# Attention scores: bank assignment of the four query tiles, the causal-mask matmuls and their semaphore counts

A Trainium2 kernel in raw Bass, reviewed for correctness before it was run.

## The reference

~~~python
import numpy as np
import jax
import jax.numpy as jnp
def _softmax(x, axis=-1):
    return jax.nn.softmax(x, axis=axis)
def _gelu(x):
    return jax.nn.gelu(x, approximate=True)
def _silu(x):
    return jax.nn.silu(x)
def _sigmoid(x):
    return jax.nn.sigmoid(x)
def _layernorm(x, axis=-1, eps=1e-05):
    m = jnp.mean(x, axis=axis, keepdims=True)
    v = jnp.var(x, axis=axis, keepdims=True)
    return (x - m) / jnp.sqrt(v + eps)
def _scatter_add(tgt, idx, src, axis=0):
    return tgt.at[idx].add(src)
def _segment_sum(src, seg, n):
    return jax.ops.segment_sum(src, seg, n)
kernel_name = 'mk_macaron_d1_jaxref_r8_08ded8'
def setup_inputs(seed: int=0):
    np.random.seed(seed)
    _w = jnp.asarray
    def _L0_attn_setup():
        import jax, jax.numpy as jnp
        import numpy as np
        B, SQ, HIDDEN = (2, 256, 256)
        HEADS, GROUPS, KVC = (16, 4, 128)
        HPG = HEADS // GROUPS
        LAYER_INDEX = 1
        SCALE = KVC ** (-0.5)
        key = jax.random.key(seed)
        k1, k2, k3, k4 = jax.random.split(key, 4)
        return {'x': jax.random.normal(k1, (B, SQ, HIDDEN), jnp.float32), 'w_q': jax.random.normal(k2, (HIDDEN, HEADS * KVC), jnp.float32) * 0.02, 'w_kv': jax.random.normal(k3, (HIDDEN, 2 * GROUPS * KVC), jnp.float32) * 0.02, 'w_dense': jax.random.normal(k4, (HEADS * KVC, HIDDEN), jnp.float32) * 0.02}
    _L0_attn_in = _L0_attn_setup()
    def _L0_ffn_setup():
        import jax, jax.numpy as jnp
        import numpy as np
        MIN_EXPERTS = 2
        NEG_INF = -1000000000.0
        def _l2norm(x, axis):
            return x / jnp.maximum(jnp.linalg.norm(x, axis=axis, keepdims=True), 1e-12)
        def _ste(x):
            return x + jax.lax.stop_gradient((x > 0).astype(x.dtype) - x)
        def _forward(hidden_states, sim_matrix, gates, q_proj, k_proj, v_proj, o_proj):
            B, T, C = hidden_states.shape
            E = gates.shape[0]
            H = q_proj.shape[-1]
            x = hidden_states.reshape(B * T, C)
            logits = _l2norm(x, -1) @ _l2norm(sim_matrix, 0) - jax.nn.sigmoid(gates)
            gated = jax.nn.relu(logits)
            mask = _ste(gated)
            inactive = jnp.sum(mask, axis=1) == 0
            fb_idx = jax.lax.top_k(logits, MIN_EXPERTS)[1]
            fb_mask = jnp.max(jax.nn.one_hot(fb_idx, E, dtype=mask.dtype), axis=1)
            mask = jnp.where(inactive[:, None] & (fb_mask > 0), jnp.ones_like(mask), mask)
            masked_logits = jnp.where(mask > 0, gated, jnp.full_like(gated, NEG_INF))
            probs = jax.nn.softmax(masked_logits, axis=-1)
            w = probs * (mask > 0)
            def mix(proj):
                pe = jnp.einsum('nc,ech->neh', x, proj)
                return jnp.einsum('ne,neh->nh', w, pe).reshape(B, T, H)
            q, k, v = (mix(q_proj), mix(k_proj), mix(v_proj))
            scale = 1.0 / jnp.sqrt(jnp.asarray(H, dtype=q.dtype))
            scores = jnp.einsum('bqh,bkh->bqk', q, k) * scale
            causal = jnp.tril(jnp.ones((T, T), dtype=bool))
            scores = jnp.where(causal[None], scores, jnp.full_like(scores, NEG_INF))
            attn = jax.nn.softmax(scores, axis=-1)
            ao = jnp.einsum('bqk,bkh->bqh', attn, v).reshape(B * T, H)
            wa = jnp.einsum('ne,nh->enh', w, ao)
            out = jnp.einsum('enh,ehc->nc', wa, o_proj)
            return out.reshape(B, T, C)
        key = jax.random.key(seed)
        ks = jax.random.split(key, 6)
        B, T, C, H, E = (4, 256, 256, 128, 16)
        xavier_qkv = float(np.sqrt(2.0 / (C + H)))
        return {'hidden_states': jax.random.normal(ks[0], (B, T, C), dtype=jnp.float32), 'sim_matrix': jax.random.normal(ks[1], (C, E), dtype=jnp.float32), 'gates': jnp.full((E,), -6.0, dtype=jnp.float32), 'q_proj': jax.random.normal(ks[2], (E, C, H), dtype=jnp.float32) * xavier_qkv, 'k_proj': jax.random.normal(ks[3], (E, C, H), dtype=jnp.float32) * xavier_qkv, 'v_proj': jax.random.normal(ks[4], (E, C, H), dtype=jnp.float32) * xavier_qkv, 'o_proj': jax.random.normal(ks[5], (E, H, C), dtype=jnp.float32) * xavier_qkv}
    _L0_ffn_in = _L0_ffn_setup()
    _d = {'L0_attn_x': _L0_attn_in['x'], 'L0_attn_w_q': _L0_attn_in['w_q'], 'L0_attn_w_kv': _L0_attn_in['w_kv'], 'L0_attn_w_dense': _L0_attn_in['w_dense'], 'L0_ffn_sim_matrix': _L0_ffn_in['sim_matrix'], 'L0_ffn_gates': _L0_ffn_in['gates'], 'L0_ffn_q_proj': _L0_ffn_in['q_proj'], 'L0_ffn_k_proj': _L0_ffn_in['k_proj'], 'L0_ffn_v_proj': _L0_ffn_in['v_proj'], 'L0_ffn_o_proj': _L0_ffn_in['o_proj']}
    _x0 = _d['L0_attn_x']
    _d['L0_attn_x'] = jax.random.normal(jax.random.fold_in(jax.random.key(seed), 1), (8, 512, 256), dtype=_x0.dtype)
    del _x0
    return _d
def reference(L0_attn_x, L0_attn_w_q, L0_attn_w_kv, L0_attn_w_dense, L0_ffn_sim_matrix, L0_ffn_gates, L0_ffn_q_proj, L0_ffn_k_proj, L0_ffn_v_proj, L0_ffn_o_proj):
    def _L0_attn_ref(x, w_q, w_kv, w_dense):
        import jax, jax.numpy as jnp
        import numpy as np
        B, SQ, HIDDEN = (2, 256, 256)
        HEADS, GROUPS, KVC = (16, 4, 128)
        HPG = HEADS // GROUPS
        LAYER_INDEX = 1
        SCALE = KVC ** (-0.5)
        b, sq, _ = x.shape
        sk = sq
        q = jnp.einsum('bsh,he->bse', x, w_q).reshape(b, sq, GROUPS, HPG, KVC)
        kv = jnp.einsum('bsh,he->bse', x, w_kv)
        k, v = jnp.split(kv, 2, axis=-1)
        k = k.reshape(b, sk, GROUPS, KVC)
        v = v.reshape(b, sk, GROUPS, KVC)
        scores = jnp.einsum('bqgpd,bkgd->bgqpk', q, k) * (SCALE / LAYER_INDEX)
        scores = scores.astype(jnp.float32) * LAYER_INDEX
        causal = jnp.arange(sq)[:, None] >= jnp.arange(sk)[None, :]
        scores = jnp.where(causal[None, None, :, None, :], scores, -jnp.inf)
        probs = jax.nn.softmax(scores, axis=-1).astype(x.dtype)
        ctx = jnp.einsum('bgqpk,bkgd->bqgpd', probs, v).reshape(b, sq, HEADS * KVC)
        return jnp.einsum('bse,eh->bsh', ctx, w_dense)
    def _L0_ffn_ref(hidden_states, sim_matrix, gates, q_proj, k_proj, v_proj, o_proj):
        import jax, jax.numpy as jnp
        import numpy as np
        MIN_EXPERTS = 2
        NEG_INF = -1000000000.0
        def _l2norm(x, axis):
            return x / jnp.maximum(jnp.linalg.norm(x, axis=axis, keepdims=True), 1e-12)
        def _ste(x):
            return x + jax.lax.stop_gradient((x > 0).astype(x.dtype) - x)
        def _forward(hidden_states, sim_matrix, gates, q_proj, k_proj, v_proj, o_proj):
            B, T, C = hidden_states.shape
            E = gates.shape[0]
            H = q_proj.shape[-1]
            x = hidden_states.reshape(B * T, C)
            logits = _l2norm(x, -1) @ _l2norm(sim_matrix, 0) - jax.nn.sigmoid(gates)
            gated = jax.nn.relu(logits)
            mask = _ste(gated)
            inactive = jnp.sum(mask, axis=1) == 0
            fb_idx = jax.lax.top_k(logits, MIN_EXPERTS)[1]
            fb_mask = jnp.max(jax.nn.one_hot(fb_idx, E, dtype=mask.dtype), axis=1)
            mask = jnp.where(inactive[:, None] & (fb_mask > 0), jnp.ones_like(mask), mask)
            masked_logits = jnp.where(mask > 0, gated, jnp.full_like(gated, NEG_INF))
            probs = jax.nn.softmax(masked_logits, axis=-1)
            w = probs * (mask > 0)
            def mix(proj):
                pe = jnp.einsum('nc,ech->neh', x, proj)
                return jnp.einsum('ne,neh->nh', w, pe).reshape(B, T, H)
            q, k, v = (mix(q_proj), mix(k_proj), mix(v_proj))
            scale = 1.0 / jnp.sqrt(jnp.asarray(H, dtype=q.dtype))
            scores = jnp.einsum('bqh,bkh->bqk', q, k) * scale
            causal = jnp.tril(jnp.ones((T, T), dtype=bool))
            scores = jnp.where(causal[None], scores, jnp.full_like(scores, NEG_INF))
            attn = jax.nn.softmax(scores, axis=-1)
            ao = jnp.einsum('bqk,bkh->bqh', attn, v).reshape(B * T, H)
            wa = jnp.einsum('ne,nh->enh', w, ao)
            out = jnp.einsum('enh,ehc->nc', wa, o_proj)
            return out.reshape(B, T, C)
        return _forward(hidden_states, sim_matrix, gates, q_proj, k_proj, v_proj, o_proj)
    x = L0_attn_x
    x = x + 0.5 * _L0_ffn_ref(_layernorm(x, axis=-1), L0_ffn_sim_matrix, L0_ffn_gates, L0_ffn_q_proj, L0_ffn_k_proj, L0_ffn_v_proj, L0_ffn_o_proj)
    x = x + _L0_attn_ref(_layernorm(x, axis=-1), L0_attn_w_q, L0_attn_w_kv, L0_attn_w_dense)
    x = x + 0.5 * _L0_ffn_ref(_layernorm(x, axis=-1), L0_ffn_sim_matrix, L0_ffn_gates, L0_ffn_q_proj, L0_ffn_k_proj, L0_ffn_v_proj, L0_ffn_o_proj)
    return x
_drawn_inputs = setup_inputs
def setup_inputs(seed=0):
    import zlib
    import numpy as np
    out = dict(_drawn_inputs(seed))
    spreads = {'L0_ffn_gates': (-6.0, 0.6)}
    factors = {'L0_attn_w_q': 8.0,
     'L0_ffn_sim_matrix': 3.716,
     'L0_ffn_q_proj': 8.0,
     'L0_ffn_k_proj': 8.0,
     'L0_ffn_v_proj': 3.191,
     'L0_ffn_o_proj': 3.233}
    for name, (base, spread) in spreads.items():
        noise = np.random.default_rng([zlib.crc32(name.encode()), seed]).standard_normal(out[name].shape)
        drawn = base * np.exp(spread * noise) if base else spread * noise
        out[name] = jnp.asarray(drawn.astype(out[name].dtype))
    for name, factor in factors.items():
        out[name] = (out[name] * factor).astype(out[name].dtype)
    return out
~~~

## The kernel before

This version passed the check below.

Parts that the change does not touch are left out, as marked.

~~~python
from contextlib import ExitStack
import concourse.bass as bass
from concourse import mybir
ALU = mybir.AluOpType
ACT = mybir.ActivationFunctionType
AX = mybir.AxisListType
F32 = mybir.dt.float32
F32R = mybir.dt.float32r
BF16 = mybir.dt.bfloat16
F16 = mybir.dt.float16
P = 128
B, SEQ, C = 8, 512, 256
CK = C // P
QT = SEQ // P
TILES = B * QT
E, H = 16, 128
HEADS, GROUPS, D = 16, 4, 128
PER = HEADS // GROUPS
LN_EPS = 1e-5
NORM_MIN = 1e-12
SCALE = float(H) ** -0.5
MASKED = -1e30
QKV = 3 * H
OG = E // 2
RING = 4
STAGE_MIX, MIX_IN_FLIGHT = 10, 4
STAGE_OUT, OUT_IN_FLIGHT = 4, 2
AHEAD = 3
ON_POOL = (5, 9, 13)
# ... lines 30 to 34 left out
def settle(eng):
    eng.nop(nofuse=True)
def tile_of(x, T):
    if isinstance(T, int):
# ... lines 39 to 42 left out
class Constants:
    def __init__(self, nc, ctx, m):
        def sb(n, shape):
            return ctx.enter_context(nc.sbuf_tensor(n, shape, F32))
        def sem(n):
            return ctx.enter_context(nc.semaphore(n))
        self.m = m
        self.sim = sb("sim", [P, CK, E])
        self.sq = sb("sim_sq", [P, CK, E])
        self.norm = sb("sim_norm", [P, E])
        self.rnorm = sb("sim_rnorm", [P, E])
        self.simn = sb("sim_unit", [P, CK, E])
        self.gate = sb("gate_rows", [P, E])
        self.loaded, self.filled, self.squared = sem("const_loaded"), sem("const_filled"), sem("sim_squared")
        self.summed, self.copied, self.clamped = sem("sim_summed"), sem("sim_copied"), sem("sim_clamped")
        self.powered, self.unit = sem("sim_powered"), sem("sim_unit_ready")
        self.hi, self.lo = sem("sim_hi_ready"), sem("sim_lo_ready")
        self.gexp, self.gsum = sem("gate_exp_ready"), sem("gate_sum_ready")
    def load(self, sp, sim_matrix, gates):
        sp.dma_start(self.sim[:], sim_matrix.rearrange("(k p) e -> p k e", p=P)).then_inc(self.loaded, 16)
        sp.dma_start(self.gate[:], gates.partition_broadcast(P)).then_inc(self.loaded, 16)
    def fill(self, pool, ones):
        m, filled = self.m, self.filled
        pool.memset(ones, 1.0).then_inc(filled, 1)
        pool.memset(m.power[:], -0.5).then_inc(filled, 1)
        pool.memset(m.ident[:], 0.0).then_inc(filled, 1)
        pool.memset(m.ident_bf[:], 0.0).then_inc(filled, 1)
        pool.memset(m.mask[:], 0.0).then_inc(filled, 1)
        pool.iota(m.rank_i[:], pattern=[[-1, E]], base=E, channel_multiplier=0).then_inc(filled, 1)
        pool.wait_ge(filled, 6)
        for ident in (m.ident, m.ident_bf):
            pool.affine_select(out=ident[:], in_=ident[:], compare_op=ALU.not_equal, fill=1.0, base=0,
                               pattern=[[-1, P]], channel_multiplier=1).then_inc(filled, 1)
        pool.affine_select(out=m.mask[:], in_=m.mask[:], compare_op=ALU.is_ge, fill=MASKED, base=0,
                           pattern=[[-1, P]], channel_multiplier=1).then_inc(filled, 1)
        pool.tensor_scalar(m.rank[:], m.rank_i[:], 1.0 / 64, None, ALU.mult).then_inc(filled, 1)
        pool.wait_ge(filled, 10)
    def inverse_norm(self, pool):
        pool.wait_ge(self.copied, 1)
        pool.tensor_scalar(self.norm[:], self.norm[:], NORM_MIN ** 2, None, ALU.max).then_inc(self.clamped, 1)
        pool.wait_ge(self.clamped, 1)
        pool.tensor_tensor(self.rnorm[:], self.norm[:], self.m.power[:, 0:E], ALU.pow).then_inc(self.powered, 1)
    def sums(self, pe, sums, ones):
        pe.wait_ge(self.filled, 1)
        pe.wait_ge(self.squared, 1)
        for k in range(CK):
            last = pe.matmul(sums, ones, self.sq[:, k], start=(k == 0), stop=(k == CK - 1))
        last.then_inc(self.summed, 1)
    def squares(self, dve):
        dve.wait_ge(self.loaded, 32)
        dve.tensor_tensor(self.sq[:], self.sim[:], self.sim[:], ALU.mult).then_inc(self.squared, 1)
    def sigmoids(self, dve):
        dve.wait_ge(self.gexp, 1)
        dve.tensor_scalar(self.gate[:], self.gate[:], 1.0, None, ALU.add).then_inc(self.gsum, 1)
# ... lines 97 to 125 left out
def mix_bank(T, e):
    return (e if not inside(T, 2) else e + e // 2) % RING
def out_bank(T, g):
    return (g if not inside(T, 0) else 3 * g + 2) % RING
def lo_of(n):
    if n in ON_POOL:
        return "pool", ON_POOL.index(n) + 1
    return "dve", n + 1 - sum(i < n for i in ON_POOL)
def ffn(nc, m, name, const, sim_matrix, gates, q_proj, k_proj, v_proj, o_proj, x_in, out):
    with ExitStack() as ctx:
        def sb(n, shape, dt=F32):
            return ctx.enter_context(nc.sbuf_tensor(f"{name}_{n}", shape, dt))
        def ps(n):
            return ctx.enter_context(nc.psum_tensor(f"{name}_{n}", [P, 512], F32))
        def sem(n):
            return ctx.enter_context(nc.semaphore(f"{name}_{n}"))
# ... lines 142 to 193 left out
        tr = ps("transposes")
        sc = ps("scores")
        pt = ps("probs_av")
        if const:
            x_first, x_rest = [sem(f"x_first{i}") for i in range(3)], sem("x_rest")
        mix_loaded, out_loaded = m.mix_loaded, m.out_loaded
        w_hi, w_lo, w_lo_pool = m.w_hi, m.w_lo, m.w_lo_pool
        nth = 0 if const else 1
        stats_done, mv_done, var_done, rstd_done = sem("stats"), sem("mv"), sem("var_eps"), sem("rstd")
        y_done, ss_done, ss_min_done, rn_done = sem("y"), sem("y_ss"), sem("y_ss_min"), sem("y_rn")
# ... lines 204 to 209 left out
        qk_tr, qk_hi, qk_lo = sem("qk_tr"), sem("qk_hi"), sem("qk_lo")
        scores_ready, smax_done, sbias_done, exp_done = sem("scores_rdy"), sem("smax"), sem("sbias"), sem("exp")
        p_rsum_done = sem("p_rsum")
        pt_tr, pt_hi, pt_lo, av_ready = sem("pt_tr"), sem("pt_hi"), sem("pt_lo"), sem("av_rdy")
# ... lines 214 to 218 left out
        def staged(eng, n):
            if n < E:
                rounds = nth * E // MIX_IN_FLIGHT + n // MIX_IN_FLIGHT + 1
                eng.wait_ge(mix_loaded[n % MIX_IN_FLIGHT], 48 * rounds)
            else:
                rounds = nth * OG // OUT_IN_FLIGHT + (n - E) // OUT_IN_FLIGHT + 1
                eng.wait_ge(out_loaded[(n - E) % OUT_IN_FLIGHT], 16 * rounds)
        def hi_done(eng, n):
            eng.wait_ge(w_hi, nth * (E + OG) + n + 1)
        def split_done(eng, n):
            where, count = lo_of(n)
            if where == "pool":
                eng.wait_ge(w_lo_pool, nth * len(ON_POOL) + count)
            else:
                eng.wait_ge(w_lo, nth * (E + OG - len(ON_POOL)) + count)
        def weight_halves(n):
# ... lines 235 to 238 left out
        def split_at(T, e):
# ... lines 240 to 243 left out
            n = E + AHEAD + e // 2
            return n if e % 2 and n < E + OG else None
        @block.sync
        def _(sp):
# ... lines 248 to 294 left out
        def _(pe):
            def bank_free(T, i):
# ... lines 297 to 301 left out
                elif p < 0:
                    if p == -1 and not inside(T, 0):
                        pe.wait_ge(out_done, OG * (T - 2))
                    else:
                        pe.wait_ge(mix_done, E * T + (-1, -1, 0, 1)[p])
                elif p % 3 == 2:
                    pe.wait_ge(out_done, OG * (T - 2) + p // 3 + 1)
                else:
                    pe.wait_ge(mix_done, E * T + p - p // 3 + 1)
            def transpose_y(T, t):
# ... lines 312 to 318 left out
            def gate_dots(T, t):
# ... lines 320 to 324 left out
                for k in range(CK):
                    for half in range(2):
                        last = pe.matmul(sc[:, 0:2 * E], yT[:, t % 2, half, k * P:(k + 1) * P], m.simw[:, k],
                                         start=(k == 0 and half == 0), stop=(k == CK - 1 and half == 1))
                last.then_inc(dots_ready, 1)
            def mix(T, t, e):
# ... lines 331 to 333 left out
                if isinstance(T, int) and T == 0:
                    split_done(pe, e)
                bank_free(T, e if not inside(T, 2) else e + e // 2)
                bank = ring[mix_bank(T, e)]
                n = 0
                for k in range(CK):
                    for h, wh in ((0, 0), (1, 0), (0, 1)):
                        last = pe.matmul(bank[:, 0:QKV], yT[:, t % 2, h, k * P:(k + 1) * P], wm[:, e, wh, k],
                                         start=(n == 0), stop=(n == 3 * CK - 1))
                        n += 1
                last.then_inc(mix_ready, 1)
            def transpose_qk(T, t):
                pe.wait_ge(merged, 2 * T + 1)
                pe.wait_ge(yT_lo, (T + 3) if inside(T + 2, 0) else TILES)
                for i in range(2):
                    last = pe.transpose(tr[:, i * P:(i + 1) * P], qkv[:, i * H:(i + 1) * H], m.ident[:])
                last.then_inc(qk_tr, 1)
            def scores(T, t):
                n = (t + 1) * P
                pe.wait_ge(qk_hi, T + 1)
                pe.wait_ge(qk_lo, T + 1)
                pe.wait_ge(dot_read, (T + 3) if inside(T + 2, 0) else TILES)
                out_ap = sc[:, 0:n].rearrange("p (j k) -> p j k", k=P)
                for i, (h, kh) in enumerate(((0, 0), (1, 0), (0, 1))):
                    pe.matmul(out_ap, qT[:, h], kT[:, 0:t + 1, kh], start=(i == 0), stop=False)
                pe.matmul(sc[:, t * P:n], m.ident_bf[:], m.mask[:], start=False, stop=True).then_inc(scores_ready, 1)
            def transpose_probs(T, t):
                pe.wait_ge(exp_done, T + 1)
                reach(pe, av_done, T)
                for j in range(t + 1):
                    last = pe.transpose(pt[:, j * P:(j + 1) * P], prob[:, j * P:(j + 1) * P], m.ident[:])
                last.then_inc(pt_tr, 1)
            def attend(T, t):
                pe.wait_ge(pt_hi, T + 1)
                pe.wait_ge(pt_lo, T + 1)
                pe.wait_ge(v_lo, T + 1)
                for j in range(t + 1):
                    for half in range(2):
                        last = pe.matmul(pt[:, 0:2 * P], v[:, j, half], pT[:, j].rearrange("p h q -> p (h q)"),
                                         start=(j == 0 and half == 0), stop=(j == t and half == 1))
                last.then_inc(av_ready, 1)
            def project(T, t, g, bank):
                if g == 0:
                    pe.wait_ge(av_lo, T + 1)
                if isinstance(T, int) and T == 0:
                    split_done(pe, E + g)
                bank_free(T + 2, g if not inside(T + 2, 0) else 3 * g + 2)
                for i, (h, wh) in enumerate(((0, 0), (1, 0), (0, 1))):
                    last = pe.matmul(bank[:], avT[:, t % 2, h], wo[:, g, wh], start=(i == 0), stop=(i == 2))
# ... lines 383 to 403 left out
            if const:
                const.sums(pe, sc[:, 0:E], odd[:, 0, 0:P])
                pe.wait_ge(const.filled, 10)
            transpose_y(0, 0)
            ffn_slots(pe, slot)
        @block.vector
        def _(dve):
# ... lines 411 to 430 left out
            def gate_dot(T, t):
                dve.wait_ge(dots_ready, T + 1)
                dve.tensor_copy(dot[:], sc[:, E:2 * E]).then_inc(logit_done, 1)
                dve.wait_ge(logit_done, 3 * T + 1)
                dve.tensor_tensor(dot[:], sc[:, 0:E], dot[:], ALU.add).then_inc(dot_read, 1)
            def gate_logit(T, t):
                dve.wait_ge(dot_read, T + 1)
# ... lines 438 to 462 left out
            def sum_mix(T, t, e):
# ... lines 464 to 467 left out
                if e < 2:
                    reach(dve, merged, 2 * T - 2)
                else:
                    dve.wait_ge(mix_done, E * T + e - 1)
                dve.wait_ge(mix_ready, E * T + e + 1)
                if e < 2:
                    dve.tensor_scalar(into, bank[:, 0:QKV], w[:, t, e:e + 1], None, ALU.mult).then_inc(mix_done, 1)
                else:
                    dve.scalar_tensor_tensor(into, bank[:, 0:QKV], w[:, t, e:e + 1], into,
                                             ALU.mult, ALU.add).then_inc(mix_done, 1)
            def sum_output(T, t, g, bank):
                dve.wait_ge(out_ready, OG * T + g + 1)
                if g == 0:
                    dve.wait_ge(w_out_done, T + 1)
                    dve.wait_ge(merged, 2 * T + 1)
                else:
                    dve.wait_ge(out_done, OG * T + g)
                x = tile_of(m.x, T)
                wt = w_out[:, t % 2]
                dve.scalar_tensor_tensor(x, bank[:, 0:C], wt[:, 2 * g:2 * g + 1], x, ALU.mult, ALU.add)
                if g == 0:
                    dve.tensor_scalar(odd[:, t % 2], bank[:, C:2 * C], wt[:, 1:2], None, ALU.mult).then_inc(out_done, 1)
                else:
                    dve.scalar_tensor_tensor(odd[:, t % 2], bank[:, C:2 * C], wt[:, 2 * g + 1:2 * g + 2], odd[:, t % 2],
                                             ALU.mult, ALU.add).then_inc(out_done, 1)
# ... lines 493 to 496 left out
            def score_max(T, t):
                dve.wait_ge(scores_ready, T + 1)
                dve.tensor_reduce(s_max[:], sc[:, 0:(t + 1) * P], AX.X, ALU.max).then_inc(smax_done, 1)
                dve.wait_ge(smax_done, T + 1)
                dve.tensor_scalar(s_bias[:], s_max[:], -SCALE, None, ALU.mult).then_inc(sbias_done, 1)
# ... lines 502 to 577 left out
            if const:
                const.copy_sums(dve, sc[:, 0:E])
                const.sigmoids(dve)
            ln_apply(0, 0)
# ... lines 582 to 602 left out
        def _(act):
# ... lines 604 to 619 left out
            def exponentials(T, t):
                n = (t + 1) * P
                act.wait_ge(scores_ready, T + 1)
                act.wait_ge(sbias_done, T + 1)
                reach(act, p_rsum_done, T)
                act.activation(prob[:, 0:n], sc[:, 0:n], ACT.Exp, bias=s_bias[:, 0:1], scale=SCALE,
                               accum_out=p_sum[:, 0:1]).then_inc(exp_done, 1)
            def split_probs(T, t):
# ... lines 628 to 666 left out
        def _(pool):
# ... lines 668 to 683 left out
            def gate_choice(T, t):
# ... lines 685 to 691 left out
                pool.tensor_scalar(gated[:], logit[:], 0.0, None, ALU.max).then_inc(pool_gate, 1)
                pool.tensor_scalar(at_second[:], logit[:], top[:, 1:2], None, ALU.is_ge)
                pool.tensor_scalar(at_first[:], logit[:], top[:, 0:1], None, ALU.is_ge).then_inc(pool_gate, 1)
                pool.wait_ge(pool_gate, n + 4)
                pool.tensor_tensor(at_rank[:], at_second[:], m.rank[:], ALU.mult).then_inc(pool_gate, 1)
# ... lines 697 to 699 left out
            def gate_chosen(T, t):
# ... lines 701 to 703 left out
                settle(pool)
                pool.tensor_scalar(fallback[:], key[:], key_top[:, 1:2], idle[:, 0:1], ALU.is_ge, ALU.mult).then_inc(pool_gate, 1)
                pool.wait_ge(pool_gate, n + 8)
                pool.tensor_tensor(chosen[:], fallback[:], active[:], ALU.add).then_inc(pool_gate, 1)
# ... lines 708 to 758 left out
            if const:
                const.fill(pool, odd[:, 0, 0:P])
            ln_rstd(0, 0)
            if const:
# ... lines 763 to 769 left out
HL = 2
K_COLS = GROUPS * D
PT_STEP = 3 * P
PT_COLS = 13 * P
LAST_LAG = 3
PROB_SCALE = 2.0 ** 15
PROB_AT = (0, P, 3 * P, 6 * P)
PROB_COLS = 10 * P
def load_attention_weights(nc, wq, wk, wv, wd, w_q, w_kv, w_dense):
# ... lines 779 to 788 left out
    with ExitStack() as ctx:
        stage = ctx.enter_context(nc.sbuf_tensor("attn_weight_stage", [P, slots, cols], F32))
        loaded = [ctx.enter_context(nc.semaphore(f"aw_loaded{i}")) for i in range(slots)]
        hi = ctx.enter_context(nc.semaphore("aw_hi"))
        lo = ctx.enter_context(nc.semaphore("aw_lo"))
# ... lines 794 to 822 left out
PROLOGUE = [("z", 0), ("z", 1), ("z", 2), ("z", 3), ("q", 0), ("k", 0)]
NEXT_ITEM = [("z", 0), ("z", 1), ("z", 2), ("z", 3), ("q", 0), ("k", 0)]
USES = [(h, place, what) for h in range(HEADS) for place, what in sorted(projections(h).items())]
ITEM_USES = len(USES)
# ... lines 827 to 829 left out
def use_of(b, what):
    if what in NEXT_ITEM:
        return len(PROLOGUE) + ITEM_USES * (b - 1) + [w for _, _, w in USES].index(what) if not (
            isinstance(b, int) and b == 0) else PROLOGUE.index(what)
    return len(PROLOGUE) + ITEM_USES * b + [w for _, _, w in USES].index(what)
def attention_slots(slot):
# ... lines 836 to 841 left out
    return run
def turn_of(i):
    return QT - 1 - i
def unit(b, h, lag):
    item, head = (b, h - lag) if h >= lag else (b - 1, h - lag + HEADS)
    number = item * HEADS + head
    if isinstance(b, int) and not 0 <= number < B * HEADS:
        return None
    return item, head, number
def attention(nc, m, w_q, w_kv, w_dense, out):
    with ExitStack() as ctx:
        def sb(n, shape, dt=F32):
            return ctx.enter_context(nc.sbuf_tensor(f"attn_{n}", shape, dt))
        def ps(n):
            return ctx.enter_context(nc.psum_tensor(f"attn_{n}", [P, 512], F32))
        def sem(n):
            return ctx.enter_context(nc.semaphore(f"attn_{n}"))
# ... lines 859 to 866 left out
        rstd = sb("ln_rstd", [P, QT])
        z = sb("z", [P, QT, C])
        zT = sb("zT", [P, HL, CK, SEQ], F32R)
        kT = sb("kT", [P, GROUPS, HL, SEQ], F32R)
        v = sb("v", [P, QT, HL, K_COLS], F32R)
        qT = sb("qT", [P, 2, HL, SEQ], F32R)
        s_bias = sb("score_neg_max", [P, 2, QT])
        p_sum = sb("prob_sum", [P, 2, QT])
        p_rsum = sb("prob_rsum", [P, 2, QT])
        expo = sb("exponentials", [P, PROB_COLS])
        p_factor = sb("prob_factor", [P, 2, QT])
        prob = sb("probs", [P, HL * PROB_COLS], F16)
        turned = sb("turned", [P, 2, HL * PROB_COLS], F16)
        pT = sb("probsT", [P, HL, PT_COLS], F32R)
        cT = sb("ctxT", [P, 2, HL, SEQ], F32R)
        pj = [ps(f"projections{i}") for i in range(2)]
        sc = [ps(f"scores{i}") for i in range(QT - 1)]
        cx = ps("ctx")
        dn = [ps("dense0"), ps("dense1")]
        stats_done, mv_done, var_done, rstd_done, z_done = sem("stats"), sem("mv"), sem("var_eps"), sem("rstd"), sem("z")
        zeroed = sem("zeroed")
        pj_ready, pj_hi, pj_lo = sem("pj_ready"), sem("pj_hi"), sem("pj_lo")
        s_ready, s_max, e_done, r_done = sem("s_ready"), sem("s_max"), sem("exp"), sem("rsum")
        p_hi, p_lo = sem("prob_hi"), sem("prob_lo")
        t_landed, t_cast = [sem(f"turned{i}") for i in range(QT // 2)], sem("probsT")
        c_ready, c_hi, c_lo = sem("c_ready"), sem("c_hi"), sem("c_lo")
        d_ready, x_added = sem("d_ready"), sem("x_added")
        if out is not None:
            stored = sem("stored")
        block = ctx.enter_context(nc.Block())
        def use_halves(n, what):
            bank = pj[n % 2]
            if what[0] == "z":
                t = what[1]
                return (bank[:, 0:C].rearrange("p (k n) -> p k n", k=CK), zT[:, 0, :, t * P:(t + 1) * P],
                        zT[:, 1, :, t * P:(t + 1) * P])
            if what[0] == "q":
                return bank[:], qT[:, what[1] % 2, 0], qT[:, what[1] % 2, 1]
            if what[0] == "k":
                return bank[:], kT[:, what[1], 0], kT[:, what[1], 1]
            pair, j = what[1:]
            at = slice(pair * 2 * D, (pair + 1) * 2 * D)
            return bank[:, 0:2 * D], v[:, j, 0, at], v[:, j, 1, at]
        def prob_halves(i):
            at = HL * PROB_AT[i]
            return prob[:, at:at + HL * (i + 1) * P]
        def prob_half(half, i):
            return prob_halves(i).rearrange("p (j h k) -> p j h k", h=HL, k=P)[:, :, half]
        def landed(n, i):
            at = HL * PROB_AT[i]
            return turned[:, n % 2, at:at + HL * (i + 1) * P]
        def pair_of(i):
            return i // 2
        def pair_columns(buffer, pair):
            at, to = HL * PROB_AT[2 * pair], HL * (PROB_AT[2 * pair + 1] + (2 * pair + 2) * P)
            return buffer[:, at:to]
        def cast(i):
            blocks = pT[:].rearrange("p h (b q) -> p b h q", q=P)
            return blocks[:, i:i + 3 * i + 1:3]
        def scores_bank(i):
            return sc[turn_of(i) % (QT - 1)]
        def done_of(n, i):
            return QT * n + turn_of(i) + 1
        def has_projection(b, h, what):
            return not (isinstance(b, int) and (b == B or (b == B - 1 and h >= 14 and what in NEXT_ITEM)))
        @block.sync
        def _(sp):
            for n in range(B * HEADS):
                for pair in (1, 0):
                    sp.wait_ge(p_lo, done_of(n, 2 * pair))
                    reach(sp, t_cast, done_of(n - 2, 2 * pair))
                    sp.dma_start_transpose(pair_columns(turned[:, n % 2], pair).rearrange("p (j q) -> p j q", q=P),
                                           pair_columns(prob, pair)).then_inc(t_landed[pair], 16)
            if out is not None:
                out_rows = out.rearrange("b (t p) c -> b p t c", p=P)
                with sp.Fori(0, B) as b:
                    sp.wait_ge(x_added, b * 2 + 2)
                    sp.dma_start(out_rows[bass.ds(b, 1)].rearrange("a p t c -> p (a t) c"),
                                 m.x[:, bass.ds(b * QT, QT), :]).then_inc(stored, 16)
                sp.wait_ge(stored, 16 * B)
        @block.tensor
        def _(pe):
            def product(out_ap, stationary, moving, first, last):
                for n, (a, c) in enumerate(((0, 0), (1, 0), (0, 1))):
                    mm = pe.matmul(out_ap, stationary(a), moving(c), start=first and n == 0, stop=last and n == 2,
                                   skip_group_check=True)
                return mm
            def project(b, n, what):
# ... lines 955 to 957 left out
                    t = what[1]
                    pe.wait_ge(z_done, b * QT + t + 1)
                    for k in range(CK):
                        mm = pe.transpose(bank[:, k * P:(k + 1) * P], z[:, t, k * P:(k + 1) * P], m.ident[:])
                elif what[0] in "qk":
                    pe.wait_ge(pj_lo, use_of(b, ("z", QT - 1)) + 1)
                    w, col = (wq, what[1] * D) if what[0] == "q" else (wk, what[1] * D)
                    for k in range(CK):
                        mm = product(bank[:], lambda a: w[:, a, k, col:col + D], lambda c: zT[:, c, k], k == 0, k == CK - 1)
                else:
                    pair, j = what[1:]
                    for k in range(CK):
                        mm = product(bank[:, 0:2 * D], lambda a: zT[:, a, k, j * P:(j + 1) * P],
                                     lambda c: wv[:, c, k, pair * 2 * D:(pair + 1) * 2 * D], k == 0, k == CK - 1)
                mm.then_inc(pj_ready, 1)
            def scores(u, i):
                b, h, n = u
                if i == QT - 1:
                    pe.wait_ge(pj_lo, use_of(b, ("q", h)) + 1)
                    pe.wait_ge(pj_lo, use_of(b, ("k", h // PER)) + 1)
                reach(pe, e_done, done_of(n, QT - 1) if i == 0 else done_of(n - 1, 0 if i == QT - 1 else i))
                width = max(i + 1, 2) * P
                product(scores_bank(i)[:, 0:width], lambda a: qT[:, h % 2, a, i * P:(i + 1) * P],
                        lambda c: kT[:, h // PER, c, 0:width], True, False)
                pe.matmul(scores_bank(i)[:, i * P:(i + 1) * P], m.ident_bf[:], m.mask[:], start=False, stop=True,
                          skip_group_check=True).then_inc(s_ready, 1)
            def attend(u):
                b, h, n = u
                pe.wait_ge(t_cast, QT * n + QT)
                if h == 0:
                    pe.wait_ge(pj_lo, use_of(b, ("v", 0, QT - 1)) + 1)
                if h == HEADS // 2:
                    pe.wait_ge(pj_lo, use_of(b, ("v", 1, QT - 1)) + 1)
                if n == 0:
                    pe.wait_ge(zeroed, HL)
                reach(pe, c_lo, n)
                g = h // PER
                for j in range(QT):
                    q0 = min(j, 2)
                    at = j * PT_STEP + q0 * P
                    mm = product(cx[:, q0 * P:SEQ], lambda a: v[:, j, a, g * D:(g + 1) * D],
                                 lambda c: pT[:, c, at:at + SEQ - q0 * P], j == 0, j == QT - 1)
                mm.then_inc(c_ready, 1)
            def dense(u, half):
                b, h, n = u
                if half == 0:
                    pe.wait_ge(c_lo, n + 1)
                if h == 0:
                    reach(pe, x_added, 2 * b - 1 + half)
                for t in (2 * half, 2 * half + 1):
                    mm = product(dn[half][:, (t % 2) * C:(t % 2 + 1) * C], lambda a: cT[:, h % 2, a, t * P:(t + 1) * P],
                                 lambda c: wd[:, c, 0, h * C:(h + 1) * C], h == 0 and t % 2 == 0, h == HEADS - 1)
                if h == HEADS - 1:
                    mm.then_inc(d_ready, 1)
            def slot(b, h):
                now, last = unit(b, h, 0), unit(b, h, LAST_LAG)
                def place(p):
                    what = projections(h).get(p)
                    if what and has_projection(b, h, what):
                        project(b + 1 if h >= 14 and what in NEXT_ITEM else b, use_index(b, h, p), what)
                if last:
                    attend(last)
                if now:
                    scores(now, 3)
                    scores(now, 2)
                place("B")
                if now:
                    scores(now, 1)
                    scores(now, 0)
                place("C")
                if last:
                    dense(last, 0)
                place("D")
                if last:
                    dense(last, 1)
                place("E")
                place("F")
            for n, what in enumerate(PROLOGUE):
                project(0, n, what)
            attention_slots(slot)(pe)
        @block.vector
        def _(dve):
            def layer_norm(b, t):
                T = b * QT + t
                dve.bn_stats(stats[:, t], tile_of(m.x, T)).then_inc(stats_done, 1)
                dve.wait_ge(stats_done, T + 1)
                reach(dve, var_done, T - QT + 1)
                settle(dve)
                dve.bn_aggr(mv[:, t], stats[:, t]).then_inc(mv_done, 1)
            def layer_norm_apply(b, t):
                T = b * QT + t
                dve.wait_ge(rstd_done, T + 1)
                if not (isinstance(b, int) and b == 0):
                    dve.wait_ge(pj_ready, use_of(b - 1, ("z", t)) + 1)
                dve.tensor_scalar(z[:, t], tile_of(m.x, T), mv[:, t, 0:1], rstd[:, t:t + 1],
                                  ALU.subtract, ALU.mult).then_inc(z_done, 1)
            def split(n, what):
                raw, hi, lo = use_halves(n, what)
                dve.wait_ge(pj_hi, n + 1)
                if what[0] == "q":
                    dve.scalar_tensor_tensor(lo, raw, SCALE, as_f32(hi), ALU.mult, ALU.subtract).then_inc(pj_lo, 1)
                else:
                    dve.tensor_tensor(lo, raw, as_f32(hi), ALU.subtract).then_inc(pj_lo, 1)
            def score_max(u, i):
                _, h, n = u
                dve.wait_ge(s_ready, QT * n + turn_of(i) + 1)
                dve.tensor_reduce(s_bias[:, h % 2, i:i + 1], scores_bank(i)[:, 0:(i + 1) * P], AX.X, ALU.max,
                                  negate=True).then_inc(s_max, 1)
            def prob_rsum(u, i):
                _, h, n = u
                dve.wait_ge(e_done, done_of(n, i))
                half = slice(i, i + 2)
                dve.reciprocal(p_rsum[:, h % 2, half], p_sum[:, h % 2, half]).then_inc(r_done, 1)
# ... lines 1071 to 1073 left out
            def split_probs(u, i):
                _, h, n = u
                dve.wait_ge(p_hi, done_of(n, i))
                at, width = PROB_AT[i], (i + 1) * P
                dve.scalar_tensor_tensor(prob_half(1, i), expo[:, at:at + width].rearrange("p (j k) -> p j k", k=P),
# ... lines 1079 to 1085 left out
            def add_to_x(b):
                for half in range(2):
                    dve.wait_ge(d_ready, 2 * b + half + 1)
                    x = m.x[:, bass.ds(b * QT + 2 * half, 2), :].rearrange("p t c -> p (t c)") if not isinstance(b, int) \
                        else m.x[:, b * QT + 2 * half:b * QT + 2 * half + 2, :].rearrange("p t c -> p (t c)")
                    dve.tensor_tensor(x, x, dn[half][:], ALU.add).then_inc(x_added, 1)
            def slot(b, h):
# ... lines 1093 to 1131 left out
        def _(act):
            def split(n, what):
                raw, hi, _ = use_halves(n, what)
                act.wait_ge(pj_ready, n + 1)
                act.activation(hi, raw, ACT.Copy, scale=SCALE if what[0] == "q" else 1.0).then_inc(pj_hi, 1)
            def exponential(u, i):
                _, h, n = u
                act.wait_ge(s_max, done_of(n, i))
                reach(act, p_lo, done_of(n - 1, i))
                at, width = PROB_AT[i], (i + 1) * P
                act.activation(expo[:, at:at + width], scores_bank(i)[:, 0:width], ACT.Exp, bias=s_bias[:, h % 2, i:i + 1],
                               accum_out=p_sum[:, h % 2, i:i + 1]).then_inc(e_done, 1)
            def split_probs(u, i):
                _, h, n = u
# ... lines 1146 to 1181 left out
        def _(pool):
            def ln_rstd(b, t):
                T = b * QT + t
                pool.wait_ge(mv_done, T + 1)
                reach(pool, rstd_done, T - QT + 1)
                settle(pool)
                pool.tensor_scalar(var_eps[:, t:t + 1], mv[:, t, 1:2], LN_EPS, None, ALU.add).then_inc(var_done, 1)
                pool.wait_ge(var_done, T + 1)
                reach(pool, z_done, T - QT + 1)
                pool.tensor_tensor(rstd[:, t:t + 1], var_eps[:, t:t + 1], m.power[:, 0:1], ALU.pow).then_inc(rstd_done, 1)
            def cast_turned(u, i):
                b, h, n = u
                pool.wait_ge(t_landed[pair_of(i)], 16 * (n + 1))
                reach(pool, c_ready, n)
                pool.tensor_copy(cast(i), landed(n, i).rearrange("p (j h q) -> p j h q", h=HL, q=P)).then_inc(t_cast, 1)
            def slot(b, h):
                u = unit(b, h, 2)
                if u:
                    if u[2] + 1 < B * HEADS:
                        pool.wait_ge(p_lo, done_of(u[2] + 1, 0))
                    for i in reversed(range(QT)):
                        cast_turned(u, i)
                if 8 <= h < 12 and not (isinstance(b, int) and b >= B - 1):
                    ln_rstd(b + 1, h - 8)
            for half in range(HL):
                at = 3 * PT_STEP + 2 * P
                pool.memset(as_f32(pT[:, half, at:at + P]), 0.0).then_inc(zeroed, 1)
            for t in range(QT):
                ln_rstd(0, t)
            attention_slots(slot)(pool)
def program(nc, inputs, out, parts=("ffn1", "attn", "ffn2")):
    x_in, w_q, w_kv, w_dense, sim_matrix, gates, q_proj, k_proj, v_proj, o_proj = inputs
    with ExitStack() as ctx:
        def sb(n, shape, dt=F32):
            return ctx.enter_context(nc.sbuf_tensor(n, shape, dt))
        m = Resident()
        m.x = sb("x", [P, TILES, C])
        m.ident = sb("ident", [P, P])
        m.ident_bf = sb("ident_bf", [P, P], BF16)
        m.mask = sb("causal_mask", [P, P], BF16)
        m.power = sb("power", [P, E])
        m.rank_i = sb("rank_i", [P, E], mybir.dt.int32)
        m.rank = sb("rank", [P, E])
        m.sig = sb("sigmoid_gates", [P, E])
        m.simw = sb("sim_weights", [P, CK, 2 * E], F32R)
        m.mix_loaded = [ctx.enter_context(nc.semaphore(f"mix_loaded{i}")) for i in range(MIX_IN_FLIGHT)]
        m.out_loaded = [ctx.enter_context(nc.semaphore(f"out_loaded{i}")) for i in range(OUT_IN_FLIGHT)]
        m.w_hi, m.w_lo, m.w_lo_pool = [ctx.enter_context(nc.semaphore(n)) for n in ("w_hi", "w_lo", "w_lo_pool")]
        const = Constants(nc, ctx, m)
        ffn(nc, m, "ffn1", const, sim_matrix, gates, q_proj, k_proj, v_proj, o_proj, x_in, None if len(parts) > 1 else out)
        if "attn" in parts:
            attention(nc, m, w_q, w_kv, w_dense, None if "ffn2" in parts else out)
        if "ffn2" in parts:
            ffn(nc, m, "ffn2", None, None, None, q_proj, k_proj, v_proj, o_proj, None, out)
_INS = ["L0_attn_x", "L0_attn_w_q", "L0_attn_w_kv", "L0_attn_w_dense", "L0_ffn_sim_matrix", "L0_ffn_gates",
        "L0_ffn_q_proj", "L0_ffn_k_proj", "L0_ffn_v_proj", "L0_ffn_o_proj"]
def kernel(**inputs):
    import numpy as _np
    import concourse.bacc as _bacc
    from concourse import mybir as _mybir
    from concourse.bass_utils import run_bass_kernel_spmd as _run
    nc = _bacc.Bacc("TRN2", target_bir_lowering=False, num_devices=1)
    arrays, args = {}, []
    for name in _INS:
        a = _np.ascontiguousarray(inputs[name])
        arrays[f"in_{name}_dram"] = a
        args.append(nc.dram_tensor(f"in_{name}_dram", a.shape, _mybir.dt.from_np(a.dtype), kind="ExternalInput").ap())
    out = nc.dram_tensor("out_0_dram", (B, SEQ, C), F32, kind="ExternalOutput").ap()
# ... lines 1250 to 1253 left out
~~~

## The change

The change removes the stall in which query tile 0 had to wait for tile 3's exponentials because both used the same scores bank. Tiles 3 and 2 now each own a bank, while the short tiles 1 and 0 share the third, tile 1 in columns 0:256 and tile 0 in columns 256:512. Their diagonal blocks are then adjacent, so one matmul against a doubled mask `mask2` masks both and raises `s_ready` by 2. The long tiles' mask matmuls move behind both of their products, and the waits on `e_done` are loosened to match.

~~~diff
--- before.py
+++ after.py
@@ -66,15 +66,15 @@
         pool.memset(ones, 1.0).then_inc(filled, 1)
         pool.memset(m.power[:], -0.5).then_inc(filled, 1)
         pool.memset(m.ident[:], 0.0).then_inc(filled, 1)
         pool.memset(m.ident_bf[:], 0.0).then_inc(filled, 1)
-        pool.memset(m.mask[:], 0.0).then_inc(filled, 1)
+        pool.memset(m.mask2[:, 0], 0.0).then_inc(filled, 1)
         pool.iota(m.rank_i[:], pattern=[[-1, E]], base=E, channel_multiplier=0).then_inc(filled, 1)
         pool.wait_ge(filled, 6)
         for ident in (m.ident, m.ident_bf):
             pool.affine_select(out=ident[:], in_=ident[:], compare_op=ALU.not_equal, fill=1.0, base=0,
                                pattern=[[-1, P]], channel_multiplier=1).then_inc(filled, 1)
-        pool.affine_select(out=m.mask[:], in_=m.mask[:], compare_op=ALU.is_ge, fill=MASKED, base=0,
+        pool.affine_select(out=m.mask2[:, 0], in_=m.mask2[:, 0], compare_op=ALU.is_ge, fill=MASKED, base=0,
                            pattern=[[-1, P]], channel_multiplier=1).then_inc(filled, 1)
         pool.tensor_scalar(m.rank[:], m.rank_i[:], 1.0 / 64, None, ALU.mult).then_inc(filled, 1)
         pool.wait_ge(filled, 10)
     def inverse_norm(self, pool):
@@ -355,9 +355,9 @@
                 pe.wait_ge(dot_read, (T + 3) if inside(T + 2, 0) else TILES)
                 out_ap = sc[:, 0:n].rearrange("p (j k) -> p j k", k=P)
                 for i, (h, kh) in enumerate(((0, 0), (1, 0), (0, 1))):
                     pe.matmul(out_ap, qT[:, h], kT[:, 0:t + 1, kh], start=(i == 0), stop=False)
-                pe.matmul(sc[:, t * P:n], m.ident_bf[:], m.mask[:], start=False, stop=True).then_inc(scores_ready, 1)
+                pe.matmul(sc[:, t * P:n], m.ident_bf[:], m.mask2[:, 0], start=False, stop=True).then_inc(scores_ready, 1)
             def transpose_probs(T, t):
                 pe.wait_ge(exp_done, T + 1)
                 reach(pe, av_done, T)
                 for j in range(t + 1):
@@ -883,9 +883,9 @@
         sc = [ps(f"scores{i}") for i in range(QT - 1)]
         cx = ps("ctx")
         dn = [ps("dense0"), ps("dense1")]
         stats_done, mv_done, var_done, rstd_done, z_done = sem("stats"), sem("mv"), sem("var_eps"), sem("rstd"), sem("z")
-        zeroed = sem("zeroed")
+        zeroed, masks_made = sem("zeroed"), sem("masks_made")
         pj_ready, pj_hi, pj_lo = sem("pj_ready"), sem("pj_hi"), sem("pj_lo")
         s_ready, s_max, e_done, r_done = sem("s_ready"), sem("s_max"), sem("exp"), sem("rsum")
         p_hi, p_lo = sem("prob_hi"), sem("prob_lo")
         t_landed, t_cast = [sem(f"turned{i}") for i in range(QT // 2)], sem("probsT")
@@ -923,9 +923,9 @@
         def cast(i):
             blocks = pT[:].rearrange("p h (b q) -> p b h q", q=P)
             return blocks[:, i:i + 3 * i + 1:3]
         def scores_bank(i):
-            return sc[turn_of(i) % (QT - 1)]
+            return sc[turn_of(i)][:] if i else sc[QT - 2][:, 2 * P:]
         def done_of(n, i):
             return QT * n + turn_of(i) + 1
         def has_projection(b, h, what):
             return not (isinstance(b, int) and (b == B or (b == B - 1 and h >= 14 and what in NEXT_ITEM)))
@@ -974,14 +974,19 @@
                 b, h, n = u
                 if i == QT - 1:
                     pe.wait_ge(pj_lo, use_of(b, ("q", h)) + 1)
                     pe.wait_ge(pj_lo, use_of(b, ("k", h // PER)) + 1)
-                reach(pe, e_done, done_of(n, QT - 1) if i == 0 else done_of(n - 1, 0 if i == QT - 1 else i))
+                if i:
+                    reach(pe, e_done, done_of(n - 1, i if i > 1 else 0))
                 width = max(i + 1, 2) * P
                 product(scores_bank(i)[:, 0:width], lambda a: qT[:, h % 2, a, i * P:(i + 1) * P],
                         lambda c: kT[:, h // PER, c, 0:width], True, False)
-                pe.matmul(scores_bank(i)[:, i * P:(i + 1) * P], m.ident_bf[:], m.mask[:], start=False, stop=True,
+            def mask_long(i):
+                pe.matmul(scores_bank(i)[:, i * P:(i + 1) * P], m.ident_bf[:], m.mask2[:, 0], start=False, stop=True,
                           skip_group_check=True).then_inc(s_ready, 1)
+            def mask_short():
+                pe.matmul(sc[QT - 2][:, P:3 * P].rearrange("p (a k) -> p a k", k=P), m.ident_bf[:], m.mask2[:],
+                          start=False, stop=True, skip_group_check=True).then_inc(s_ready, 2)
             def attend(u):
                 b, h, n = u
                 pe.wait_ge(t_cast, QT * n + QT)
                 if h == 0:
@@ -1019,20 +1024,24 @@
                     attend(last)
                 if now:
                     scores(now, 3)
                     scores(now, 2)
+                    mask_long(3)
+                    mask_long(2)
                 place("B")
                 if now:
                     scores(now, 1)
                     scores(now, 0)
+                    mask_short()
                 place("C")
                 if last:
                     dense(last, 0)
                 place("D")
                 if last:
                     dense(last, 1)
                 place("E")
                 place("F")
+            pe.wait_ge(masks_made, 1)
             for n, what in enumerate(PROLOGUE):
                 project(0, n, what)
             attention_slots(slot)(pe)
         @block.vector
@@ -1202,8 +1211,9 @@
                     for i in reversed(range(QT)):
                         cast_turned(u, i)
                 if 8 <= h < 12 and not (isinstance(b, int) and b >= B - 1):
                     ln_rstd(b + 1, h - 8)
+            pool.tensor_copy(m.mask2[:, 1], m.mask2[:, 0]).then_inc(masks_made, 1)
             for half in range(HL):
                 at = 3 * PT_STEP + 2 * P
                 pool.memset(as_f32(pT[:, half, at:at + P]), 0.0).then_inc(zeroed, 1)
             for t in range(QT):
@@ -1217,9 +1227,9 @@
         m = Resident()
         m.x = sb("x", [P, TILES, C])
         m.ident = sb("ident", [P, P])
         m.ident_bf = sb("ident_bf", [P, P], BF16)
-        m.mask = sb("causal_mask", [P, P], BF16)
+        m.mask2 = sb("causal_mask_pair", [P, 2, P], BF16)
         m.power = sb("power", [P, E])
         m.rank_i = sb("rank_i", [P, E], mybir.dt.int32)
         m.rank = sb("rank", [P, E])
         m.sig = sb("sigmoid_gates", [P, E])
~~~

## The check

The check is the build for the chip, then a run in the instruction-level simulator with its race detector on. The run must end, and the outputs must be finite and agree with the reference within bounds. The ways it can end:

A. it passes
B. a data race: two accesses to the same memory (SBUF, PSUM or DRAM) that nothing orders, a PSUM bank conflict among them
C. a semaphore race: a wait that different increments can meet, or an increment or clear that is not ordered with a wait and can change what the wait sees
D. deadlock or hang: instructions wait on each other for ever, whether the build finds the cycle, the simulator stops, or the run times out
E. NaN or inf turns up in an output or on the way
F. wrong values: finite, but they differ from the reference by more than the check allows
G. a read of memory that was never written or still holds another tile's data, or an access out of bounds
H. the build refuses the kernel: no space, an operand or instruction that the hardware rules do not allow, or a check of the builder such as low-precision accumulation
I. the chip stops the program with an error

## The review, before the run

**Accumulation state of the shared bank `sc[2]` (highest risk).** `scores_bank(1)` is `sc[2][:]` and `scores_bank(0)` is `sc[2][:, 2 * P:]`. In a slot the PE issues `scores(now, 1)`, `scores(now, 0)`, `mask_short()`.

1. `scores(now, 1)` calls `product(..., True, False)`. Its first matmul has start set, and the three matmuls fill columns 0:256. Their written bits are now set.
2. `scores(now, 0)` also passes `first=True`, so its first matmul on columns 256:512 has start set. The Trainium skill's PSUM page says such a matmul clears the written bits of the whole 2 KiB bank in the quadrants it writes, and leaves the data alone. All 128 partitions are written, so tile 1's bits in columns 0:256 are cleared. Columns 256:512 end with bits set.
3. `mask_short` writes columns 128:384 with `start=False`. In 256:384 the bits are set and the mask is added, as intended. In 128:256 the bits are clear, so the mask overwrites tile 1's diagonal scores.

Tile 1's diagonal block then holds 0 on and below the diagonal and -1e30 above it, with q·k lost. This happens for rows 128..255 of every head and every item.

The kernel itself shows that the simulator clears bank-wide. `dense` sets start only for `h == 0 and t % 2 == 0`. The odd half relies on that clear to overwrite the previous item's sums, and that code passed. `skip_group_check=True` on the products and the mask matmul turns off a check that might have objected.

**Size of the error.** All values stay finite: the row maximum is over real scores and zeros, and the exponentials of -1e30 are 0. Scores have a spread of roughly 0.8, and in row 255 half of the keys get score 0 instead. The changed attention output passes through the second FFN, whose q and k weights are scaled by 8, so its sharp softmax amplifies the difference.

**Reads of `sc[2]` by two engines.** `exponential(u, 1)` on ACT waits only for `s_max` of tile 1, so it can overlap `score_max(u, 0)` on DVE in the same bank. The columns are disjoint and both are reads. The skill says the chip reports even this as a collision. Whether the race detector counts two reads is uncertain, so this is the second suspicion.

**PE against readers.** For i=1 the PE waits for `done_of(n - 1, 0)` = 4n, which covers both short tiles of the previous unit. Tile 0 follows in PE order. Tiles 3 and 2 wait for their own previous exponentials, and each has its own bank. The +2 comes after both short tiles are complete, so DVE never reads `sc[2]` while the PE writes it. Safe.

**`s_ready` counts.** Each unit adds 1+1+2 = 4. Waits at 4n+1, 4n+2, 4n+3 and 4n+4 are met in order, and the PE is the only incrementer. Safe.

**Deadlock.** The waits on `e_done`, taken in PE order, are weaker than before, and tile 0's wait on tile 3's exponentials is gone; the new wait on `masks_made` is met by Pool's first copy, which waits for nothing. No cycle is added.

**`mask2`.** Plane 0 is written by `const.fill` on Pool, behind `filled` 10. Plane 1 is copied on Pool before `masks_made`, and the PE waits for that before its prologue. Both FFNs read plane 0 only. Safe.

**`s_bias`, `p_sum`, `expo`.** They are indexed by `h % 2` or guarded by `p_lo`. The PE still cannot run two units ahead of `e_done`. Safe.

**Shapes.** `sc[QT - 2][:, P:3 * P]` viewed as [P, 2, P] matches `m.mask2[:]`. Tile 0's unused columns 384:512 are never read by `score_max`. Safe.

**Space.** `mask2` costs 256 more bytes per partition. By estimate the attention phase sits close to 208 KiB but still fits.

The least trusted place is `scores(now, 0)` starting a group in the bank where tile 1's group is still waiting for its mask.

Chances: A 3%, B 9%, C 1%, D 1%, E 1%, F 80%, G 1%, H 3%, I 1%.

Forecast: F.

## The result

The version failed with a data race.

~~~text
PsumBankConflict: PSUM bank conflict (core 0): Activation READ(attn_scores2) and the earlier DVE READ(attn_scores2) both use PSUM bank 4, partitions 0-31, and nothing orders them: the earlier instruction is DVE instruction #1791 and engine Activation is only synchronized with DVE instructions through #1790. Two engines may not access one 2048-byte PSUM bank within the same 32-partition quadrant at the same time, reads included and whether or not their bytes overlap (here partitions 0-127 on DVE and 0-127 on Activation): the bank is one single-ported RAM per partition and the hardware does not arbitrate. On trn2 the NEFF runs to completion and NRT reports TRAINIUM_NC_ERROR_TYPE_PSUM_COLLISION (NRT_EXEC_COMPLETED_WITH_ERR, code 1004), a colliding read can return corrupted data and a colliding Activation or DVE write is mostly dropped; measured for every pairing of a PE write, an Activation read or write and a DVE read or write in one block, clean across quadrants and across banks. Order the two with a semaphore wait, or put them on different banks. (neuron-cc's scheduler fences such pairs, in a pass concourse does not run; Tile serializes the accesses to each PSUM bank.)
Prior Instruction I-21441 : DVE TensorReduce wait:S[attn_s_ready]>=4 out=[dt.float32@attn_score_neg_max_set:[[8, 128], [1, 1]]] in=[dt.float32@attn_scores2_set+256:[[512, 128], [1, 128]]] op=AluOpType.max axis=AxisListType.X negate=True  update:S[attn_s_max]++1
Current Instruction I-25539 : ACT Activation wait:S[attn_s_max]>=3 out=[dt.float32@attn_exponentials_set+128:[[1280, 128], [1, 256]], dt.float32@attn_prob_sum_set+1:[[8, 128], [1, 1]]] in=[dt.float32@attn_scores2_set:[[512, 128], [1, 256]], dt.float32@attn_score_neg_max_set+1:[[8, 128], [1, 1]], 1, 0] func=ActivationFunctionType.Exp  update:S[attn_exp]++1
~~~

## The repair

A later version passed the same check. Against the failing version:

~~~diff
--- before.py
+++ after.py
@@ -973,19 +973,19 @@
             def scores(u, i):
                 b, h, n = u
                 if i == QT - 1:
                     pe.wait_ge(pj_lo, use_of(b, ("q", h)) + 1)
                     pe.wait_ge(pj_lo, use_of(b, ("k", h // PER)) + 1)
                 if i:
                     reach(pe, e_done, done_of(n - 1, i if i > 1 else 0))
                 width = max(i + 1, 2) * P
                 product(scores_bank(i)[:, 0:width], lambda a: qT[:, h % 2, a, i * P:(i + 1) * P],
-                        lambda c: kT[:, h // PER, c, 0:width], True, False)
+                        lambda c: kT[:, h // PER, c, 0:width], i > 0, False)
             def mask_long(i):
                 pe.matmul(scores_bank(i)[:, i * P:(i + 1) * P], m.ident_bf[:], m.mask2[:, 0], start=False, stop=True,
                           skip_group_check=True).then_inc(s_ready, 1)
             def mask_short():
                 pe.matmul(sc[QT - 2][:, P:3 * P].rearrange("p (a k) -> p a k", k=P), m.ident_bf[:], m.mask2[:],
                           start=False, stop=True, skip_group_check=True).then_inc(s_ready, 2)
             def attend(u):
                 b, h, n = u
                 pe.wait_ge(t_cast, QT * n + QT)
@@ -1139,19 +1139,19 @@
             attention_slots(slot)(dve)
         @block.scalar
         def _(act):
             def split(n, what):
                 raw, hi, _ = use_halves(n, what)
                 act.wait_ge(pj_ready, n + 1)
                 act.activation(hi, raw, ACT.Copy, scale=SCALE if what[0] == "q" else 1.0).then_inc(pj_hi, 1)
             def exponential(u, i):
                 _, h, n = u
-                act.wait_ge(s_max, done_of(n, i))
+                act.wait_ge(s_max, done_of(n, 0 if i == 1 else i))
                 reach(act, p_lo, done_of(n - 1, i))
                 at, width = PROB_AT[i], (i + 1) * P
                 act.activation(expo[:, at:at + width], scores_bank(i)[:, 0:width], ACT.Exp, bias=s_bias[:, h % 2, i:i + 1],
                                accum_out=p_sum[:, h % 2, i:i + 1]).then_inc(e_done, 1)
             def split_probs(u, i):
                 _, h, n = u
                 act.wait_ge(r_done, 4 * n + 4 - i // 2 * 2)
                 reach(act, t_landed[pair_of(i)], 16 * n)
                 at, width = PROB_AT[i], (i + 1) * P
~~~

## Which parts matter

Each of these was run through the same check:

- only the part of the repair at lines 982 to 982 (from `lambda c: kT[:, h // PER, c, 0:width], True, False)`) of the failing version: failed with a data race, as before
- only the part of the repair at lines 1148 to 1148 (from `act.wait_ge(s_max, done_of(n, i))`) of the failing version: gave wrong values ("output 0 (8, 512, 256): relative error 8.844e-02 (under 2e-2 is asked for); farthest at (2, 384, 24): 10.61898422241211 for -2.352159023284912")

## Why

**The fault.** Two reads of one PSUM bank by two engines have no order between them. The change moves tile 0 into tile 1's bank: `return sc[turn_of(i)][:] if i else sc[QT - 2][:, 2 * P:]`. Tile 1 is `sc[2][:]` and tile 0 is `sc[2][:, 2 * P:]`. Before, `sc[turn_of(i) % (QT - 1)]` put tile 1 in `sc[2]` and tile 0 in `sc[0]`, so the two could be read at once.

`exponential` kept its old wait, `act.wait_ge(s_max, done_of(n, i))`, which covers the maximum of its own tile and of the tiles before it, but not that of tile 0.

**Order of events, unit n = 0.**

1. `mask_short` raises `s_ready` by 2, from 2 to 4. Both short tiles become ready together.
2. DVE runs `score_max` for i = 1 (wait 3), which brings `s_max` to 3. Its wait for i = 0, `s_ready>=4`, is already met, so DVE reads `sc[2]` columns 256:384.
3. ACT's `exponential` for i = 1 waits for `done_of(0, 1)` = `turn_of(1) + 1` = 3. That is met by step 2's first reduce, so ACT may read `sc[2]` columns 0:256 while DVE reads the same bank.

The message shows this pair. The DVE TensorReduce has `wait:S[attn_s_ready]>=4` and input `attn_scores2_set+256`, 128 columns. The Activation has `wait:S[attn_s_max]>=3` and input `attn_scores2_set`, 256 columns. ACT is synchronized with DVE only through #1790, and the reduce of tile 0 is #1791. That the columns are disjoint and both accesses are reads does not help, because the conflict is by bank and quadrant.

**The repair.** The line that removes the race is `act.wait_ge(s_max, done_of(n, 0 if i == 1 else i))`. For i = 1 it waits for 4n + 4, so tile 0's reduce has finished before ACT touches the bank. This is a real ordering, not a silenced check. The next unit is covered by an existing wait: PE's `reach(pe, e_done, done_of(n - 1, i if i > 1 else 0))` holds tile 1's new scores until both short exponentials are done, and DVE reads only after those scores.

The other line, `i > 0` in place of `True` in `product`, has nothing to do with the race: alone, it failed with the same race. It repairs a second, independent fault. With `True`, tile 0's first matmul sets start in a bank where tile 1 is still waiting for its mask. That clears tile 1's written bits in columns 0:256. `mask_short` then overwrites tile 1's diagonal block (columns 128:256) with mask values instead of adding to it.

With only the wait changed, the run reached the comparison and gave relative error 8.844e-02 against 2e-2. With `i > 0`, tile 1's own start has cleared the whole bank, so tile 0's first matmul overwrites and the rest accumulate. This relies on `scores(now, 1)` being issued before `scores(now, 0)`.

So both lines are needed to pass, but the race is what the check met first.

**Not settled.** No run shows how much time the added wait costs ACT. Giving tile 0 a bank of its own would also separate the reads, but no spare bank is visible among the eight the attention phase allocates (not run).

## On a chip

Yes, if the two reads overlap in time: the tool message and the Trainium skill's PSUM page say that a ScalarE read and a VectorE read of one bank and quadrant collide even at disjoint columns, the run ends with status 1004, and colliding reads can get wrong data. An overlap is possible, since DVE's wait for tile 0 is already met when tile 1's reduce releases ACT, but no run on a chip is shown. Even without an overlap, the start-flag fault would leave wrong scores, since a start clears the written bits of the whole bank in the quadrants it writes.

## The review in hindsight

The review found the exact pair: "`exponential(u, 1)` on ACT waits only for `s_max` of tile 1, so it can overlap `score_max(u, 0)` on DVE in the same bank." It then chose F and gave B 9%. The step that went wrong is "Whether the race detector counts two reads is uncertain, so this is the second suspicion." It had just cited the rule that reads collide, and the check counts a PSUM bank conflict as a data race, so the uncertainty was assumed rather than worked out.

It also did not ask which of its two faults would be met first. The unordered reads occur in the first unit, n = 0, while wrong values show only when outputs are compared after the run. The old `scores_bank`, which kept tiles 1 and 0 in different banks, was a further sign that the unchanged ACT wait depended on that separation.

The start-flag analysis was right: the run with only the wait repaired gave wrong values, as predicted. The supporting figure, "Scores have a spread of roughly 0.8", was not derived.

## What to carry to other kernels

When two tiles are moved into one PSUM bank, list every engine that reads or writes the bank and check that each pair on different engines is ordered, two reads at disjoint columns included. A wait that was enough for one tile per bank may have to cover the neighbour's last reader too. Check the start flags as well: a second start in the bank clears the bits of a group that is still open there in the same quadrants. When two faults are found, ask which the check meets first, since a conflict during the run comes before any comparison of outputs.
